# A change to a kernel

A Trainium2 kernel in Tile for eight cores. Each change is traced through the code before it is run; then its result is given, and at the end why.

## The inputs

From the reference program:

~~~python
kernel_name = 'mk_sandwich_d1_jaxref_r4_e464f4'
def setup_float32(seed: int=0):
    np.random.seed(seed)
    _w = jnp.asarray
    def _L0_attn_setup():
        import jax, jax.numpy as jnp
        import numpy as np
        EPS = 1e-06
        N_HEADS = 16
        def _stable_softmax(x):
            x_max = jax.lax.stop_gradient(jnp.max(x, axis=-1, keepdims=True))
            exp_x = jnp.exp(jnp.clip(x - x_max, -50.0, 50.0))
            return exp_x / (jnp.sum(exp_x, axis=-1, keepdims=True) + EPS)
        key = jax.random.key(0)
        k1, k2, k3 = jax.random.split(key, 3)
        B, S, D = (2, 512, 256)
        x = jax.random.normal(k1, (B, S, D), dtype=jnp.float32)
        Wqkv = jax.random.normal(k2, (3 * D, D), dtype=jnp.float32) * 0.02
        Wout = jax.random.normal(k3, (D, D), dtype=jnp.float32) * (0.02 / np.sqrt(2))
        return {'x': x, 'Wqkv': Wqkv, 'Wout': Wout}
    _L0_attn_in = _L0_attn_setup()
    def _L0_ffn_setup():
        import jax, jax.numpy as jnp
        import numpy as np
        D_IN, D_HID = (256, 1024)
        def _ternary(key, shape):
            return jax.random.randint(key, shape, -1, 2).astype(jnp.float32)
        def _tlin(x, w, s):
            return jnp.einsum('bsi,oi->bso', x, w) * s
        key = jax.random.key(0)
        ks = jax.random.split(key, 12)
        inv = lambda fan: 1.0 / np.sqrt(fan).astype(np.float32)
        return {'x': jax.random.normal(ks[0], (4, 512, D_IN), dtype=jnp.float32), 'w1_w': _ternary(ks[1], (D_HID, D_IN)), 'w1_s': jax.random.uniform(ks[2], (D_HID,), dtype=jnp.float32) * inv(D_IN), 'w2_w': _ternary(ks[3], (D_HID, D_IN)), 'w2_s': jax.random.uniform(ks[4], (D_HID,), dtype=jnp.float32) * inv(D_IN), 'h1_w': _ternary(ks[5], (D_HID, D_HID)), 'h1_s': jax.random.uniform(ks[6], (D_HID,), dtype=jnp.float32) * inv(D_HID), 'h2_w': _ternary(ks[7], (D_HID, D_HID)), 'h2_s': jax.random.uniform(ks[8], (D_HID,), dtype=jnp.float32) * inv(D_HID), 'w3_w': _ternary(ks[9], (D_IN, D_HID)), 'w3_s': jax.random.uniform(ks[10], (D_IN,), dtype=jnp.float32) * inv(D_HID)}
    _L0_ffn_in = _L0_ffn_setup()
    _d = {'L0_attn_x': _L0_attn_in['x'], 'L0_attn_Wqkv': _L0_attn_in['Wqkv'], 'L0_attn_Wout': _L0_attn_in['Wout'], 'L0_ffn_w1_w': _L0_ffn_in['w1_w'], 'L0_ffn_w1_s': _L0_ffn_in['w1_s'], 'L0_ffn_w2_w': _L0_ffn_in['w2_w'], 'L0_ffn_w2_s': _L0_ffn_in['w2_s'], 'L0_ffn_h1_w': _L0_ffn_in['h1_w'], 'L0_ffn_h1_s': _L0_ffn_in['h1_s'], 'L0_ffn_h2_w': _L0_ffn_in['h2_w'], 'L0_ffn_h2_s': _L0_ffn_in['h2_s'], 'L0_ffn_w3_w': _L0_ffn_in['w3_w'], 'L0_ffn_w3_s': _L0_ffn_in['w3_s']}
    _x0 = _d['L0_attn_x']
    _d['L0_attn_x'] = jax.random.normal(jax.random.fold_in(jax.random.key(0), 1), (4, 1024, 256), dtype=_x0.dtype)
    del _x0
    return _d
def setup_inputs():
    return {k: jnp.asarray(v).astype(jnp.bfloat16) for k, v in setup_float32(0).items()}
~~~

## The kernel

This version passes the check below.

~~~python
import contextlib
import concourse.bass as bass
import concourse.tile as tile
from concourse import mybir
from concourse.libnrt import PhysicalAddress, get_dma_mask_from_physical, logical_to_physical_core_id
BF = mybir.dt.bfloat16
F32 = mybir.dt.float32
ALU = mybir.AluOpType
ACT = mybir.ActivationFunctionType
PSUM = bass.MemoryType.PSUM
ET = mybir.EngineType
BLOCKS = ((0, 128), (128, 128), (256, 128), (384, 128))
AVN = 2
LAT = {"P": 200, "A": 200, "D": 150, "G": 80}
SWITCH = 1283
class Task:
    def __init__(self, eng, cost, deps, emit, prio, alloc=None, n=0, frees=()):
        self.eng, self.cost, self.deps, self.emit, self.prio = eng, cost, [d for d in deps if d is not None], emit, prio
        self.alloc, self.n, self.frees = alloc, n, frees
        self.end = None
    def ready(self):
        t = 0
        for d in self.deps:
            if d.end is None:
                return None
            same = d.eng == self.eng
            t = max(t, d.end + (0 if same and self.eng in "PA" else 130 if same else LAT[d.eng]))
        return t
class Scheduler:
    def __init__(self, start):
        self.tasks, self.free = [], {e: start for e in "PADG"}
        self.slots = {"s": [start] * 3, "m": [start] * 2}
        self.taken = {"s": 0, "m": 0}
        self.gelu = False
        self.cols = []
    def add(self, *a, **k):
        self.tasks.append(Task(*a, **k))
        return self.tasks[-1]
    def slot_time(self, kind, n):
        w, k = self.slots[kind], self.taken[kind]
        return max(w[(k + i) % len(w)] for i in range(n))
    def run(self):
        todo = {e: [t for t in self.tasks if t.eng == e] for e in "PADG"}
        exps = sum(t.prio == "exp" for t in todo["A"])
        spairs = sum(t.alloc == "s" for t in todo["P"])
        while any(todo.values()):
            best = None
            for e in "PADG":
                cands = []
                for t in todo[e]:
                    r = t.ready()
                    if r is None:
                        continue
                    pool = t.alloc
                    if pool == "m*":
                        pool = "m"
                        if spairs == 0 and self.slot_time("s", t.n) < self.slot_time("m", t.n):
                            pool = "s"
                    if pool:
                        r = max(r, self.slot_time(pool, t.n))
                    cands.append((max(r, self.free[e]), t, pool))
                if not cands:
                    continue
                if e == "A":
                    gel = [c for c in cands if c[1].prio == "gelu"]
                    other = [c for c in cands if c[1].prio != "gelu"]
                    if gel and other and not self.gelu:
                        starving = not any(t.prio >= 100 and t.ready() is not None for t in todo["P"])
                        cands = gel if starving else other
                    elif gel and other:
                        cands = gel
                first = min(c[0] for c in cands)
                pr = lambda c: (c[1].prio if not isinstance(c[1].prio, str) else 0, c[0])
                c = min((c for c in cands if c[0] <= first + (20 if e == "P" else 0)), key=pr)
                if best is None or c[0] < best[0][0]:
                    best = (c, e)
            assert best is not None, "no task can run"
            (start, t, pool), e = best
            if e == "A":
                g = t.prio == "gelu"
                if (g and not self.gelu) or (t.prio == "exp" and self.gelu):
                    start += SWITCH
                    self.gelu = g
                exps -= t.prio == "exp"
            t.end = start + t.cost
            self.free[e] = t.end
            if pool:
                w, k = self.slots[pool], self.taken[pool]
                t.held = [(pool, (k + i) % len(w)) for i in range(t.n)]
                for kind, i in t.held:
                    w[i] = 1 << 60
                self.taken[pool] += t.n
                spairs -= t.alloc == "s"
            t.pool = pool
            for owner, i in t.frees:
                kind, k = owner.held[i]
                self.slots[kind][k] = t.end + LAT[e]
            todo[e].remove(t)
            t.emit()
def input_shard_spec():
    return {"L0_attn_x": (("core_a", "core_b"), None, None)}
def kernel(tc, ins, outs):
    with contextlib.ExitStack() as es:
        Kernel(tc, ins, outs[0], es).run()
class Kernel:
    def __init__(self, tc, ins, out, es):
        self.tc, self.nc, self.ins, self.out, self.es = tc, tc.nc, ins, out, es
        pool = lambda **k: es.enter_context(tc.tile_pool(**k))
        self.cp = pool(name="const", bufs=1)
        self.wk = pool(name="work", bufs=2)
        self.pp = pool(name="pt", bufs=20)
        self.ps_s = pool(name="ps_s", bufs=3, space=PSUM)
        self.ps_m = pool(name="ps_m", bufs=2, space=PSUM)
    def run(self):
        self.loads()
        self.consts()
        self.main()
    def loads(self):
        nc, cp, ins = self.nc, self.cp, self.ins
        x = ins["L0_attn_x"][0, :, :]
        self.xs = xs = cp.tile([128, 8, 256], BF, name="xs")
        xv = x.rearrange("(h i p) d -> p i h d", h=2, p=128)
        for i in range(4):
            (nc.sync if i == 0 else nc.scalar).dma_start(out=xs[:, 2 * i:2 * i + 2, :], in_=xv[:, i, :, :])
        def wT(name, rows, cols):
            t = cp.tile([128, cols // 128, rows], BF, name=name + "T")
            nc.sync.dma_start_transpose(out=t[:], in_=ins[name][:, :])
            return t
        self.wqkvT = wT("L0_attn_Wqkv", 768, 256)
        srow = cp.tile([32, 128], BF, name="srow")
        nc.vector.memset(srow[:], 0.0)
        for i, n in enumerate(("w1", "w2", "h1", "h2")):
            nc.sync.dma_start(out=srow[8 * i:8 * i + 8, :], in_=ins[f"L0_ffn_{n}_s"][:].rearrange("(m p) -> m p", p=128))
        self.srow = srow
        self.s3 = cp.tile([128, 256], BF, name="s3")
        nc.sync.dma_start(out=self.s3[:], in_=ins["L0_ffn_w3_s"][:].unsqueeze(0).to_broadcast([128, 256]))
        self.woT = wT("L0_attn_Wout", 256, 256)
        self.raw = {}
        for n, r, c in (("w1", 1024, 256), ("w2", 1024, 256), ("h1", 1024, 1024), ("h2", 1024, 1024), ("w3", 256, 1024)):
            self.raw[n] = wT(f"L0_ffn_{n}_w", r, c)
        half = nc.sync.partition_id() % 2
        self.xo = []
        for b, (q0, nq) in enumerate(BLOCKS):
            t = cp.tile([128, 256], BF, name=f"xo{b}")
            nc.sync.dma_start(out=t[0:nq, :], in_=x[bass.ds(nc.sync.snap(half * 512 + q0), nq), :])
            self.xo.append(t)
        self.half = nc.tensor.snap(nc.tensor.partition_id() % 2)
    def consts(self):
        nc, cp = self.nc, self.cp
        warm = cp.tile([128, 1], F32, name="warm")
        self.ones = cp.tile([128, 256], BF, name="ones")
        nc.vector.memset(self.ones[:], 1.0)
        self.mhalf = cp.tile([128, 1], F32, name="mhalf")
        nc.gpsimd.memset(self.mhalf[:], -0.5)
        nc.scalar.activation(out=warm[:], in_=self.mhalf[:], func=ACT.Exp)
        self.ident = ident = cp.tile([128, 128], BF, name="ident")
        nc.gpsimd.memset(ident[:], 1.0)
        nc.gpsimd.affine_select(out=ident[:], in_=ident[:], compare_op=ALU.is_equal, fill=0.0, base=0, pattern=[[-1, 128]], channel_multiplier=1)
        msk = cp.tile([128, 4, 2], F32, name="msk")
        nc.gpsimd.memset(msk[:], 1.0)
        nc.gpsimd.affine_select(out=msk[:], in_=msk[:], compare_op=ALU.is_ge, fill=0.0, base=0, pattern=[[-32, 4], [-16, 2]], channel_multiplier=1)
        nc.gpsimd.affine_select(out=msk[:], in_=msk[:], compare_op=ALU.is_ge, fill=0.0, base=15, pattern=[[32, 4], [16, 2]], channel_multiplier=-1)
        self.m2 = m2 = cp.tile([128, 2], F32, name="m2")
        nc.gpsimd.tensor_tensor(out=msk[:, 0:2, :], in0=msk[:, 0:2, :], in1=msk[:, 2:4, :], op=ALU.add)
        nc.gpsimd.tensor_tensor(out=m2[:], in0=msk[:, 0, :], in1=msk[:, 1, :], op=ALU.add)
        self.KT = cp.tile([128, 2, 1024], BF, name="KT")
        self.Qm = cp.tile([128, 2, 2, 512], BF, name="Qm")
        self.V = cp.tile([128, 8, 16, 17], BF, name="V")
        nc.gpsimd.memset(self.V[:, :, :, 16:17], 1.0)
        self.xT = cp.tile([128, 2, 1024], BF, name="xT")
    def s_slot(self):
        return self.ps_s.tile([128, 2, 512], F32, name="s")
    def rstd(self, var, tag):
        n = var.shape[1]
        p = var.shape[0]
        r = self.wk.tile([128, n], F32, name="r" + tag, bufs=4)
        self.nc.vector.tensor_scalar(out=var, in0=var, scalar1=1e-5, scalar2=None, op0=ALU.add)
        self.nc.gpsimd.tensor_tensor(out=r[0:p, :], in0=var, in1=self.mhalf[0:p, :].to_broadcast([p, n]), op=ALU.pow)
        return r[0:p, :]
    def stats(self, src, tag):
        nc, wk = self.nc, self.wk
        p = src.shape[0]
        st = wk.tile([128, 6], F32, name="st" + tag)
        mv = wk.tile([128, 2], F32, name="mv" + tag)
        nc.vector.bn_stats(out=st[0:p, :], in_=src)
        nc.vector.bn_aggr(out=mv[0:p, :], in_=st[0:p, :])
        return mv[0:p, 0:1], self.rstd(mv[0:p, 1:2], tag)
    def p_stats(self, p):
        nc, wk = self.nc, self.wk
        mv = wk.tile([128, 2, 2], F32, name="mv1", bufs=4)
        sts = [wk.tile([128, 6], F32, name=f"st1{h}") for h in range(2)]
        for h in range(2):
            nc.vector.bn_stats(out=sts[h][:], in_=self.xs[:, 2 * p + h, :])
        for h in range(2):
            nc.vector.bn_aggr(out=mv[:, h, :], in_=sts[h][:])
        self.st1[p] = mv, self.rstd(mv[:, :, 1], "1")
    def p_norm(self, p):
        self.p_xn(p)
        self.p_turn(p)
    def p_xn(self, p):
        nc = self.nc
        mv, r = self.st1.pop(p)
        self.xn[p] = xn = self.wk.tile([128, 2, 256], BF, name="xn")
        for h in range(2):
            nc.vector.tensor_scalar(out=xn[:, h, :], in0=self.xs[:, 2 * p + h, :], scalar1=mv[:, h, 0:1], scalar2=r[:, h:h + 1], op0=ALU.subtract, op1=ALU.mult)
    def p_turn(self, p):
        pT = self.m_bank().bitcast(BF)[:, 0:512].rearrange("p (h d t) -> p h d t", h=2, d=2)
        for h in range(2):
            for d in range(2):
                self.nc.tensor.transpose(out=pT[:, h, d, :], in_=self.xn[p][:, h, d * 128:(d + 1) * 128], identity=self.ident[:])
        self.pT[p] = pT
    def xT_of(self, p, d):
        return self.xT[:, d, :].rearrange("p (h t) -> p h t", h=2)[:, :, p * 128:(p + 1) * 128]
    def p_xT(self, p):
        self.nc.vector.tensor_copy(out=self.xT[:].rearrange("p d (h t) -> p h d t", h=2)[:, :, :, p * 128:(p + 1) * 128], in_=self.pT.pop(p))
    def p_k(self, p, bank=None, evac=True):
        nc, W = self.nc, self.wqkvT
        self.pk[p] = pk = (self.m_bank() if bank is None else bank).rearrange("p (g h t) -> p g h t", g=2, h=2)
        for g in range(2):
            for d in range(2):
                nc.tensor.matmul(pk[:, g, :, :], lhsT=W[:, d, 256 + g * 128:256 + (g + 1) * 128], rhs=self.xT_of(p, d), start=d == 0, stop=d == 1)
        if evac:
            self.p_kev(p)
    def p_kev(self, p):
        o = self.KT[:, :, p * 256:(p + 1) * 256].rearrange("p g (h t) -> p g h t", h=2)
        if p == 0:
            self.nc.scalar.copy(out=o, in_=self.pk[p])
        else:
            self.nc.vector.tensor_copy(out=o, in_=self.pk[p])
    def p_q(self, q0, nq, bank=None, evac=True):
        nc, W = self.nc, self.wqkvT
        self.pq[q0] = pq = (self.m_bank() if bank is None else bank)[:, 0:2 * nq].rearrange("p (g t) -> p g t", g=2)
        for d in range(2):
            rhs = self.xT[:, d, bass.ds(self.half * 512 + q0, nq)]
            for g in range(2):
                nc.tensor.matmul(pq[:, g, :], lhsT=W[:, d, g * 128:(g + 1) * 128], rhs=rhs, start=d == 0 and g == 0, stop=d == 1, skip_group_check=True)
        if evac:
            self.p_qev(0)
    def p_qev(self, b):
        q0, nq = BLOCKS[b]
        self.nc.vector.tensor_tensor(out=self.Qm[:, :, :, q0:q0 + nq], in0=self.pq[q0].unsqueeze(2).to_broadcast([128, 2, 2, nq]),
                                     in1=self.m2[:].unsqueeze(1).unsqueeze(3).to_broadcast([128, 2, 2, nq]), op=ALU.mult)
    def p_v(self, p):
        nc = self.nc
        self.pv[p] = pv = self.m_bank().rearrange("p (t h d) -> p t h d", t=2, d=16)
        for h in range(2):
            for d in range(2):
                nc.tensor.matmul(pv[:, h, :, :], lhsT=self.xT[:, d, h * 512 + p * 128:h * 512 + (p + 1) * 128], rhs=self.wqkvT[:, d, 512:768], start=d == 0, stop=d == 1)
    def p_vev(self, p):
        self.nc.vector.tensor_copy(out=self.V[:, 2 * p:2 * p + 2, :, 0:16], in_=self.pv[p])
    def p_scales(self):
        self.psc = self.m_bank().bitcast(BF)[:, 0:32]
        self.nc.tensor.transpose(out=self.psc, in_=self.srow[:], identity=self.ident[0:32, 0:32])
    def p_scev(self):
        nc = self.nc
        nc.vector.tensor_copy(out=self.sc[:], in_=self.psc)
        nc.vector.tensor_scalar(out=self.sc[:, 8:16], in0=self.sc[:, 8:16], scalar1=0.5, scalar2=None, op0=ALU.mult)
    def s_pair(self, t):
        nc = self.nc
        b, kt, nk = self.periods[t]
        q0, nq = BLOCKS[b]
        ss = [self.s_slot(), self.s_slot()]
        for k in range(nk):
            for g in range(2):
                for j in range(4):
                    c = (k * 2 + g) * 2 * nq
                    nc.tensor.matmul(ss[j // 2][:, j % 2, c:c + 2 * nq], lhsT=self.KT[32 * j:32 * j + 32, g, (kt + k) * 128:(kt + k + 1) * 128],
                                     rhs=self.Qm[32 * j:32 * j + 32, g, :, q0:q0 + nq], start=True, stop=True)
        return ss
    def exp_unit(self, s):
        P = self.pp.tile([128, 2, 512], BF, name="P")
        self.nc.scalar.activation(out=P[:].rearrange("p a b -> p (a b)"), in_=s[:].rearrange("p a b -> p (a b)"), func=ACT.Exp, scale=0.25)
        return P
    def attention(self):
        add, nc = self.sch.add, self.nc
        P = {}
        exp_of, av_prev, group = {}, None, []
        for t, (b, kt, nk) in enumerate(self.periods):
            cell = {}
            def s_emit(t=t, cell=cell):
                cell["s"] = self.s_pair(t)
            sp = add("P", 480, self.need(b, kt, nk) + [self.last_s], s_emit, 0, alloc="s", n=2)
            self.last_s = sp
            es = []
            for h in range(2):
                def e_emit(t=t, h=h, cell=cell):
                    P[t, h] = self.exp_unit(cell["s"][h])
                es.append(add("A", 904, [sp, self.last_e], e_emit, "exp", frees=[(sp, h)]))
                self.last_e = es[-1]
            group.append((t, es))
            if len(group) == AVN or kt + nk == 8:
                items, group = group, []
                first = self.periods[items[0][0]][1] == 0
                cell = {}
                def av_emit(items=items, cell=cell):
                    cell["p"] = self.av_mm([(t, [P[t, 0], P[t, 1]]) for t, _ in items])
                deps = [e for _, es in items for e in es] + self.vneed(kt, nk)
                av = add("P", 420 * len(items) * nk, deps + [av_prev], av_emit, 30 if kt + nk < 8 else 5, alloc="m*", n=1)
                def ev_emit(b=b, first=first, cell=cell):
                    self.av_sum(b, first, cell["p"])
                ev = add("D", 350, [av, self.av_ev.get(b)], ev_emit, 1, frees=[(av, 0)])
                self.av_ev[b] = ev
                if kt + nk == 8:
                    self.post(b, ev)
    def av_mm(self, items):
        nc = self.nc
        b, kt0, nk = self.periods[items[0][0]]
        nq = BLOCKS[b][1]
        kts = len(items) * nk
        pa = self.m_bank()[0:nq, 0:272].rearrange("p (h d) -> p h d", d=17)
        first = True
        for t, Ps in items:
            _, kt, nk = self.periods[t]
            for k in range(nk):
                for j in range(4):
                    for g in range(2):
                        for i in range(2):
                            H, c = g * 8 + 2 * j + i, ((k * 2 + g) * 2 + i) * nq
                            nc.tensor.matmul(pa[:, H, :], lhsT=Ps[j // 2][:, j % 2, c:c + nq], rhs=self.V[:, kt + k, H, :],
                                             start=first, stop=kt + k == kt0 + kts - 1 and H == 15, skip_group_check=True)
                            first = False
        return pa
    def av_sum(self, b, first, pa):
        nc, nq = self.nc, BLOCKS[b][1]
        if first:
            self.av[b] = self.wk.tile([128, 16, 17], F32, name="av")[0:nq, :, :]
            nc.vector.tensor_copy(out=self.av[b], in_=pa)
        else:
            nc.vector.tensor_tensor(out=self.av[b], in0=pa, in1=self.av[b], op=ALU.add)
    def post(self, b, ev):
        add, nc, wk = self.sch.add, self.nc, self.wk
        q0, nq = BLOCKS[b]
        c = {}
        def norm():
            av = self.av[b]
            den = wk.tile([128, 16], F32, name="den")[0:nq, :]
            nc.vector.tensor_scalar(out=den, in0=av[:, :, 16], scalar1=1e-6, scalar2=None, op0=ALU.add)
            rden = wk.tile([128, 16], F32, name="rden")[0:nq, :]
            nc.vector.reciprocal(out=rden, in_=den)
            c["o"] = wk.tile([128, 256], BF, name="o")[0:nq, :]
            nc.vector.tensor_tensor(out=c["o"].rearrange("p (h d) -> p h d", d=16), in0=av[:, :, 0:16], in1=rden.unsqueeze(2).to_broadcast([nq, 16, 16]), op=ALU.mult)
        d1 = add("D", 840, [ev], norm, 0)
        def turn(src, dst, dep, bufs):
            def t1():
                c["pT"] = self.m_bank().bitcast(BF)[:, 0:2 * nq].rearrange("p (d t) -> p d t", d=2)
                for d in range(2):
                    nc.tensor.transpose(out=c["pT"][:, d, :], in_=c[src][:, d * 128:(d + 1) * 128], identity=self.ident[0:nq, 0:nq])
            p = add("P", 140, [dep], t1, 1, alloc="m*", n=1)
            def t2():
                c[dst] = wk.tile([128, 2, 128], BF, name=dst, bufs=bufs)[:, :, 0:nq]
                nc.vector.tensor_copy(out=c[dst], in_=c["pT"])
            return add("D", 200, [p], t2, 0, frees=[(p, 0)])
        d2 = turn("o", "oT", d1, 2)
        def proj():
            c["pa"] = self.m_bank()[0:nq, 0:256]
            for d in range(2):
                nc.tensor.matmul(c["pa"], lhsT=c["oT"][:, d, :], rhs=self.woT[:, d, :], start=d == 0, stop=d == 1)
        p2 = add("P", 262, [d2], proj, 1, alloc="m*", n=1)
        def evac():
            c["t"] = wk.tile([128, 256], F32, name="t2")[0:nq, :]
            nc.vector.tensor_copy(out=c["t"], in_=c["pa"])
        d3 = add("D", 331, [p2], evac, 0, frees=[(p2, 0)])
        def st2():
            c["s2"] = self.stats(c["t"], "2")
        d4 = add("D", 740, [d3], st2, 0)
        g4 = add("G", 660, [d4], lambda: None, 0)
        def resid():
            mu, r = c["s2"]
            nc.vector.tensor_scalar(out=c["t"], in0=c["t"], scalar1=mu, scalar2=r, op0=ALU.subtract, op1=ALU.mult)
            c["x1"] = wk.tile([128, 256], F32, name="x1", bufs=4)[0:nq, :]
            nc.vector.tensor_tensor(out=c["x1"], in0=c["t"], in1=self.xo[b][0:nq, :], op=ALU.add)
            c["s3"] = self.stats(c["x1"], "3")
        d5 = add("D", 1650, [g4], resid, 0)
        g5 = add("G", 660, [d5], lambda: None, 0)
        def ln():
            mu, r = c["s3"]
            c["xn"] = wk.tile([128, 256], BF, name="xn3")[0:nq, :]
            nc.vector.tensor_scalar(out=c["xn"], in0=c["x1"], scalar1=mu, scalar2=r, op0=ALU.subtract, op1=ALU.mult)
        d6 = add("D", 323, [g5], ln, 0)
        d7 = turn("xn", "x1T", d6, 4)
        self.ffn(b, c, d7)
    def ffn(self, b, c, x1t):
        add, nc, wk, R = self.sch.add, self.nc, self.wk, self.raw
        q0, nq = BLOCKS[b]
        last = b == len(BLOCKS) - 1
        base = 100 + 10 * b
        ns = 66 if nq == 128 else 35
        ev = lambda n: round((n * nq + 62) / 0.96)
        view = lambda p, m: p[:, 0:m * nq].rearrange("p (m t) -> p m t", t=nq)
        scale = lambda i, m0, m: self.sc[:, 8 * i + m0:8 * i + m0 + m].unsqueeze(2).to_broadcast([128, m, nq])
        sc12 = self.sc[:, 0:16].rearrange("p (w m) -> p w m", w=2)
        hs = []
        def tiles():
            c["hT"] = wk.tile([128, 8, 128], BF, name="hT")[:, :, 0:nq]
            c["z"] = wk.tile([128, 2, 8, 128], F32, name="z")[:, :, :, 0:nq]
            c["th"] = wk.tile([128, 8, 128], F32, name="th")[:, :, 0:nq]
        zs = []
        for q in range(4):
            def mm(q=q):
                if q == 0:
                    tiles()
                c["p", q] = view(self.m_bank(), 4).rearrange("p (w m) t -> p w m t", w=2)
                for w, Wt in enumerate((R["w1"], R["w2"])):
                    for mi in range(2):
                        m = q * 2 + mi
                        for d in range(2):
                            nc.tensor.matmul(c["p", q][:, w, mi, :], lhsT=Wt[:, d, m * 128:(m + 1) * 128], rhs=c["x1T"][:, d, :], start=d == 0, stop=d == 1)
            p = add("P", 8 * ns, [x1t], mm, base, alloc="m*", n=1)
            def evac(q=q):
                m = slice(q * 2, q * 2 + 2)
                nc.vector.tensor_tensor(out=c["z"][:, :, m, :], in0=c["p", q], in1=sc12[:, :, m].unsqueeze(3).to_broadcast([128, 2, 2, nq]), op=ALU.mult)
            zs.append(add("D", ev(4), [p], evac, 2, frees=[(p, 0)]))
            step = 1 if last else 2
            if (q + 1) % step == 0:
                m0, m1 = (q + 1 - step) * 2, (q + 1) * 2
                def tanh(m0=m0, m1=m1):
                    nc.scalar.activation(out=c["th"][:, m0:m1, :], in_=c["z"][:, 0, m0:m1, :], func=ACT.Tanh, scale=0.5)
                def mul(m0=m0, m1=m1):
                    nc.vector.tensor_tensor(out=c["z"][:, 1, m0:m1, :], in0=c["z"][:, 0, m0:m1, :], in1=c["z"][:, 1, m0:m1, :], op=ALU.mult)
                def gate(m0=m0, m1=m1):
                    nc.vector.scalar_tensor_tensor(out=c["hT"][:, m0:m1, :], in0=c["th"][:, m0:m1, :], scalar=1.0, in1=c["z"][:, 1, m0:m1, :], op0=ALU.add, op1=ALU.mult)
                a = add("A", round((m1 - m0) * nq * 0.833 + 93), zs[-step:], tanh, -1)
                d = add("D", ev(m1 - m0), zs[-step:], mul, 3)
                hs.append(add("D", ev(m1 - m0), [a, d], gate, 3))
        cur, cdeps = "hT", hs
        for li, Wt in enumerate((R["h1"], R["h2"])):
            key, pre = f"g{li}", f"pre{li}"
            def out_tiles(key=key, pre=pre):
                c[key] = wk.tile([128, 8, 128], BF, name=key)[:, :, 0:nq]
                c[pre] = wk.tile([128, 8, 128], F32, name=pre)[:, :, 0:nq]
            evs = []
            if last:
                prev = None
                for kq in range(4):
                    def mm(kq=kq, Wt=Wt, cur=cur, li=li, out_tiles=out_tiles):
                        if kq == 0:
                            out_tiles()
                            c["b", li] = [view(self.m_bank(), 4) for _ in range(2)]
                        for k in (2 * kq, 2 * kq + 1):
                            for m in range(8):
                                nc.tensor.matmul(c["b", li][m // 4][:, m % 4, :], lhsT=Wt[:, k, m * 128:(m + 1) * 128], rhs=c[cur][:, k, :],
                                                 start=k == 0 and m % 4 == 0, stop=k == 7, skip_group_check=True)
                    prev = add("P", 16 * ns, [cdeps[kq], prev], mm, base, **(dict(alloc="m*", n=2) if kq == 0 else {}))
                    if kq == 0:
                        owner = prev
                for q in range(4):
                    def evac(q=q, li=li, pre=pre):
                        m = 2 * q
                        nc.vector.tensor_tensor(out=c[pre][:, m:m + 2, :], in0=c["b", li][q // 2][:, m % 4:m % 4 + 2, :], in1=scale(2 + li, m, 2), op=ALU.mult)
                    evs.append([add("D", ev(2), [prev], evac, 2, frees=[(owner, q // 2)] if q % 2 else ())])
            else:
                for m2 in range(4):
                    def mm(m2=m2, Wt=Wt, cur=cur, out_tiles=out_tiles):
                        if m2 == 0:
                            out_tiles()
                        c["p", m2] = p = view(self.m_bank(), 2)
                        for m in range(2):
                            mm_ = m2 * 2 + m
                            for k in range(8):
                                nc.tensor.matmul(p[:, m, :], lhsT=Wt[:, k, mm_ * 128:(mm_ + 1) * 128], rhs=c[cur][:, k, :], start=k == 0, stop=k == 7)
                    p = add("P", 16 * ns, cdeps, mm, base + 1 + li, alloc="m*", n=1)
                    def evac(m2=m2, li=li, pre=pre):
                        nc.vector.tensor_tensor(out=c[pre][:, m2 * 2:m2 * 2 + 2, :], in0=c["p", m2], in1=scale(2 + li, m2 * 2, 2), op=ALU.mult)
                    evs.append(add("D", ev(2), [p], evac, 2, frees=[(p, 0)]))
                evs = [evs]
            cdeps = []
            n = len(evs)
            for i, e in enumerate(evs):
                def gelu(i=i, n=n, key=key, pre=pre):
                    m = slice(i * 8 // n, (i + 1) * 8 // n)
                    nc.scalar.activation(out=c[key][:, m, :], in_=c[pre][:, m, :], func=ACT.Gelu)
                cdeps.append(add("A", round(8 // n * nq * 0.833 + 93), e, gelu, "gelu"))
            cur = key
        def out():
            c["py"] = self.m_bank()[0:nq, 0:256]
            for k in range(8):
                nc.tensor.matmul(c["py"], lhsT=c[cur][:, k, :], rhs=R["w3"][:, k, :], start=k == 0, stop=k == 7)
        p = add("P", 1050, cdeps, out, base + 3, alloc="m*", n=1)
        def evac():
            c["t4"] = wk.tile([128, 256], F32, name="t4")[0:nq, :]
            nc.vector.tensor_tensor(out=c["t4"], in0=c["py"], in1=self.s3[0:nq, :], op=ALU.mult)
        d = add("D", 331, [p], evac, 0, frees=[(p, 0)])
        def st4():
            c["s4"] = self.stats(c["t4"], "4")
        d = add("D", 740, [d], st4, 4)
        g = add("G", 660, [d], lambda: None, 0)
        def fin():
            mu, r = c["s4"]
            nc.vector.tensor_scalar(out=c["t4"], in0=c["t4"], scalar1=mu, scalar2=r, op0=ALU.subtract, op1=ALU.mult)
            f = self.cp.tile([128, 256], BF, name=f"fin{b}")
            nc.vector.tensor_tensor(out=f[0:nq, :], in0=c["t4"], in1=c["x1"], op=ALU.add)
            self.send(b, f)
        add("D", 790, [g], fin, 4)
    def m_bank(self):
        if self.sch.pool == "s":
            return self.s_slot()[:, 0, :]
        return self.ps_m.tile([128, 512], F32, name="pm")[:]
    def main(self):
        nc = self.nc
        self.every = self.cp.tile([128, len(BLOCKS), 7, 256], BF, name="every")
        self.periods = [(b, kt, 128 // nq) for b, (_, nq) in enumerate(BLOCKS) for kt in range(0, 8, 128 // nq)]
        self.st1, self.pT, self.av, self.av_ev = {}, {}, {}, {}
        self.xn, self.pk, self.pq, self.pv = {}, {}, {}, {}
        self.cc = None
        self.last_s = self.last_e = None
        self.sch = sch = Scheduler(0)
        sch.pool = "m"
        warm = self.s_slot()
        def fill(k):
            for _ in range(k):
                nc.tensor.matmul(warm[:, 0, 0:256], lhsT=self.ones[:, 0:128], rhs=self.ones[:], start=True, stop=True)
        fill(16)
        self.p_stats(0)
        self.p_norm(0)
        self.p_stats(1)
        fill(5)
        self.p_xT(0)
        self.p_stats(2)
        self.p_k(0, self.s_slot()[:, 0, :])
        self.p_q(0, 128, self.s_slot()[:, 0, :])
        fill(4)
        self.p_norm(1)
        fill(4)
        self.p_xT(1)
        self.p_stats(3)
        nc.gpsimd.memset(self.every[:], 0.0)
        add = sch.add
        xts = {0: None, 1: None}
        self.kdone, self.vdone, self.qdone = {0: None}, {}, {0: None}
        for p in range(1, 4):
            if p > 1:
                xn = add("D", 512, [], lambda p=p: self.p_xn(p), 0)
                tt = add("P", 270, [xn], lambda p=p: self.p_turn(p), 2, alloc="m", n=1)
                xts[p] = add("D", 331, [tt], lambda p=p: self.p_xT(p), 0, frees=[(tt, 0)])
            k = add("P", 525, [xts[p]], lambda p=p: self.p_k(p, evac=False), 3, alloc="m", n=1)
            self.kdone[p] = add("D", 598, [k], lambda p=p: self.p_kev(p), 0, frees=[(k, 0)])
        for p in range(4):
            v = add("P", 525, [xts[p]], lambda p=p: self.p_v(p), 4 + p, alloc="m", n=1)
            self.vdone[p] = add("D", 598, [v], lambda p=p: self.p_vev(p), 0, frees=[(v, 0)])
        for b in range(1, len(BLOCKS)):
            q = add("P", 370, [xts[3], self.vdone[3]], lambda b=b: self.p_q(*BLOCKS[b], evac=False), 8 + b, alloc="m", n=1)
            self.qdone[b] = add("D", 602, [q], lambda b=b: self.p_qev(b), 1, frees=[(q, 0)])
        sc = add("P", 20, [self.vdone[3]], self.p_scales, 9, alloc="m", n=1)
        add("D", 300, [sc], self.p_scev, 1, frees=[(sc, 0)])
        self.sc = self.cp.tile([128, 32], F32, name="sc")
        self.attention()
        for t in sch.tasks:
            if t.alloc:
                t.emit = (lambda f=t.emit, t=t: (setattr(sch, "pool", t.pool), f()))
        sch.run()
    def need(self, b, kt, nk):
        return [self.kdone[(kt + nk - 1) // 2], self.qdone[b]]
    def vneed(self, kt, nk):
        return [self.vdone[(kt + nk - 1) // 2]]
    def send(self, b, fin):
        tc, nc, every = self.tc, self.nc, self.every
        if self.cc is None:
            self.cc = self.es.enter_context(tc.collective(replica_groups=[list(range(8))], shared_outs=[every[:]], sems=len(BLOCKS)))
            self.cc.wait_entry_barrier(synchronizes=[every[:]])
        cc = self.cc
        q0, nq = BLOCKS[b]
        for arm in tc.SwitchCoreId([ET.Pool], n=256):
            rank = arm.logical % 8
            chip = [logical_to_physical_core_id(arm.logical - rank + r, arm.node_id_4, trn_type="TRN2") for r in range(8)]
            if rank == 0:
                total = sum(get_dma_mask_from_physical(p, chip[0]).bit_count() for p in chip[1:])
                cc.wait_inc(cc.sems[b], total, acquire=[every[:, b, :, :]])
            else:
                to = PhysicalAddress.from_phys(chip[0])
                cc.remote_dma(every[0:nq, b, rank - 1, :], fin[0:nq, :], remote_sem=cc.sems[b], pid=to.pnc, routing_id=to.rid,
                              dma_engine_mask=get_dma_mask_from_physical(chip[rank], chip[0]))
        rows = self.out[:, :, :].flatten_outer_dims().rearrange("(r q) d -> q r d", r=8)[q0:q0 + nq, :, :]
        nc.scalar.dma_start(out=rows[:, 0, :], in_=fin[0:nq, :])
        nc.sync.dma_start(out=rows[:, 1:8, :], in_=every[0:nq, b, :, :])
~~~

## The check

Each version is built for the chip and then run in the instruction-level simulator with its race detector on. The run must end, and the outputs must be finite and agree with the reference within bounds. A version can fail by a data race, a semaphore race, a deadlock, NaN or inf, wrong values, a read of memory that it has not written, or a refusal by the build. The simulator fills memory that was never written with NaN and refuses most reads of bytes that still belong to an earlier tile. Tile gives a tile its slot at its first write; tiles of one tag take their slots in the order in which the code first writes them, while other ready work may be reordered; a deadlock over slots is found when the kernel is built. The race detector takes semaphore waits and drains, with what follows from them, as order. Queue order serves between TensorE's matmuls and transposes, except in the row-tile case below; on another engine it does not order a compute instruction's write after an earlier compute instruction's read, whatever the distance. It also counts as data races, when nothing orders them, two engines on one PSUM bank and 32-partition quadrant, reads included; two matmuls from different row tiles of one tiling mode into one bank and quadrant; and two Pool instructions in which different Q7 cores both read or both write the same 16 partitions, the cores being counted from each operand's start partition. A wait on an engine's compute instruction covers its earlier compute instructions. Most reads of SBUF or PSUM bytes last written under another tensor's name are refused, padding included.

## Change 1, to the kernel above

~~~diff
--- before.py
+++ after.py
@@ -113,7 +113,8 @@
         self.ps_m = pool(name="ps_m", bufs=2, space=PSUM)
     def run(self):
         self.loads()
-        self.consts()
+        with self.tc.manual_schedule(engines={ET.PE, ET.Activation, ET.DVE, ET.Pool}):
+            self.consts()
         self.main()
     def loads(self):
         nc, cp, ins = self.nc, self.cp, self.ins
@@ -166,7 +167,6 @@
         self.KT = cp.tile([128, 2, 1024], BF, name="KT")
         self.Qm = cp.tile([128, 2, 2, 512], BF, name="Qm")
         self.V = cp.tile([128, 8, 16, 17], BF, name="V")
-        nc.gpsimd.memset(self.V[:, :, :, 16:17], 1.0)
         self.xT = cp.tile([128, 2, 1024], BF, name="xT")
     def s_slot(self):
         return self.ps_s.tile([128, 2, 512], F32, name="s")
@@ -509,21 +509,20 @@
         def fill(k):
             for _ in range(k):
                 nc.tensor.matmul(warm[:, 0, 0:256], lhsT=self.ones[:, 0:128], rhs=self.ones[:], start=True, stop=True)
-        fill(16)
-        self.p_stats(0)
-        self.p_norm(0)
-        self.p_stats(1)
-        fill(5)
-        self.p_xT(0)
-        self.p_stats(2)
-        self.p_k(0, self.s_slot()[:, 0, :])
-        self.p_q(0, 128, self.s_slot()[:, 0, :])
-        fill(4)
-        self.p_norm(1)
-        fill(4)
-        self.p_xT(1)
-        self.p_stats(3)
-        nc.gpsimd.memset(self.every[:], 0.0)
+        with self.tc.manual_schedule(engines={ET.PE, ET.Activation, ET.DVE, ET.Pool}):
+            fill(18)
+            self.p_stats(0)
+            self.p_stats(1)
+            self.p_norm(0)
+            fill(2)
+            self.p_xT(0)
+            self.p_q(0, 128, self.s_slot()[:, 0, :])
+            self.p_k(0, self.s_slot()[:, 0, :])
+            self.p_norm(1)
+            self.p_stats(2)
+            self.p_xT(1)
+            self.p_stats(3)
+            nc.gpsimd.memset(self.V[:, :, :, 16:17], 1.0)
         add = sch.add
         xts = {0: None, 1: None}
         self.kdone, self.vdone, self.qdone = {0: None}, {}, {0: None}
~~~

### Trace

1. The diff, in its order.
 - `run`: `self.consts()` now sits in `tc.manual_schedule` over PE, Activation, DVE and Pool. It touches `warm`, `ones`, `mhalf`, `ident`, `msk` and `m2`.
 - `consts`: the Pool memset of `V[:, :, :, 16:17]` is removed.
 - `main`: the prologue is wrapped in the same context. Fills go from 16+5+4+4 to 18+2, `p_stats(1)` moves before `p_norm(0)`, `p_q` before `p_k`, and `p_stats(2)` after `p_norm(1)`. It touches tags `s`, `pm`, `mv1`, `st10`, `st11`, `r1` and `xn`.
 - `main`: the V memset reappears at the end of the prologue.
 - `main`: `nc.gpsimd.memset(self.every[:], 0.0)` is removed and no line adds it back.

2. `consts` in code order. Does each read follow its write? `ones` is written by DVE, and `mhalf` by Pool before ACT reads it with `func=ACT.Exp`. `ident` gets a memset, then `affine_select`. `msk` gets a memset, two selects and an add of halves; `m2` is then written from `msk[:, 0, :]` and `msk[:, 1, :]`. Every producer stands before its consumer, so keeping this order on each queue creates no backward wait. The Pool operands all start at partition 0, so a given core serves the same partitions in each instruction. The inner behaviour of `manual_schedule` is not printed; only the orders it could fix can be checked.

3. PSUM tag `s`, 3 buffers of `[128, 2, 512]` F32, which is 2 banks each. First writes are `warm` (slot 0) in `fill(18)`, the bank for `p_q` (slot 1) and the bank for `p_k` (slot 2). Can one of them wait for a slot released only by later code? Three tiles take three slots, and the last use of `warm` is `fill(2)`, before both. The first `s_pair` takes slots 0 and 1, whose users (`fill`, `p_qev(0)`) stand earlier. No cycle arises. Banks in all: 3·2 + 2 = 8, unchanged.

4. PSUM tag `pm`, 2 buffers. `p_turn(0)` takes slot 0 and `p_turn(1)` slot 1. Their readers are `p_xT(0)` and `p_xT(1)`, both inside the block. The next `pm` user is a scheduled task and reuses slot 0 after `p_xT(0)`. This closes on the `self.pT.pop(p)` copy that stands before it.

5. SBUF tags. `mv1` and `r1` have 4 buffers and are allotted in the order p = 0, 1, 2, 3; exactly four are taken. `st10` and `st11` have 2 buffers each: p=2 reuses the slot of p=0, whose reader `bn_aggr` was issued long before. `xn` has 2 buffers: p=0 and p=1 here, while p=2 comes in a task and waits for the transposes of p=0. Does `p_norm(0)` find `st1[0]`? Yes, `p_stats(0)` stores it, and `st1[1]`, `st1[2]` and `st1[3]` are stored before their `pop`.

6. Same-engine order on DVE: `bn_aggr` writes `mv`, and `tensor_scalar` in `rstd` updates it. Pool then runs `pow`, and `p_xn` reads `r` as a pointer scalar. DVE order alone gives no data visibility, but these tiles all carry recorded accesses from which Tile draws its semaphores, and the context names engines for ordering rather than opening a critical section. No wait is written by hand in either version, so no explicit wait is lost.

7. `p_q` before `p_k`. `p_q(0, 128, ...)` reads `xT[:, d, half*512 + 0 .. +128]`. The writer `p_xT(0)` fills tokens 0..127 and 512..639, for `half` 0 or 1 alike, so the bytes are written. `p_k(0)` reads both pieces. `p_xT(1)` writes 128..255 and 640..767 afterwards; a whole-tile dependence through the dynamic slice only makes DVE wait on an already issued PE read. `p_qev(0)` reads `m2`, made in step 2. `p_kev(0)` writes `KT[:, :, 0:256]` on ACT before the first `s_pair`. PSUM: q is in slot 1 and k in slot 2, in different banks, so the DVE and ACT evacuations do not share a bank.

8. `V[:, :, :, 16:17]`. Its first reader is `av_mm`, with `rhs=self.V[:, kt + k, H, :]`, issued from `sch.run()` after the prologue. The memset stands before it and `p_vev` writes columns 0:16 only. All 17 columns are therefore written before the first AV matmul. On Pool the memset's neighbours are the `pow` instructions, from partition 0 and on other bytes.

9. `every`, `[128, 4, 7, 256]` BF. Who writes it now? A search of the printed code leaves one writer: `cc.remote_dma(every[0:nq, b, rank - 1, :], fin[0:nq, :], ...)`. It runs in the arms with `rank != 0`, and its target is `PhysicalAddress.from_phys(chip[0])`, so the bytes land in rank 0's SBUF. Rank 0 runs only `cc.wait_inc(...)` with `acquire=[every[:, b, :, :]]`.
 For b=0 on rank 0: ranks 1..7 fill slices 0..6 of block 0, and the wait takes the total. The read is covered. b=1, 2 and 3 go the same way.
 For b=0 on rank 1: its remote write leaves for rank 0's slice 0. Nothing sends to rank 1, because every sender uses `chip[0]`. Its own `every` stays as it was at start.

10. Is the reader limited to rank 0? The line is `nc.sync.dma_start(out=rows[:, 1:8, :], in_=every[0:nq, b, :, :])`. It stands after the `for arm in tc.SwitchCoreId` loop, at the indentation of the function body, with no condition on rank. Every core executes it for b = 0..3. With the memset gone, ranks 1 to 7 read 7·256 BF values on each of 128 partitions that no instruction on any core has written there. The simulator holds such bytes as NaN.

11. Can another line fill them? `wait_entry_barrier(synchronizes=[every[:]])` and `shared_outs=[every[:]]` name the tile, but nothing printed makes them store data. Whether the builder already objects to the missing local write is not printed. `shared_outs=[every[:]]` and `acquire=[every[:, b, :, :]]` name the tile before the read, so a plain complaint of an unwritten tile at build is not likely.

12. Weighing. The reordered prologue holds in slots, banks and producers. The removed memset of `every` leaves seven of eight cores with an unconditional read of never-written SBUF, on every schedule. The refused read is met at the `sync` DMA of the first block sent, before the NaN in the output could be judged. The forecast is a failure by reading unwritten memory; NaN in an output is the nearest alternative, and a refusal at build follows it.

Verdict before the run: it reads memory that it has not written, or goes out of bounds (chance of passing: 4 in 100).

### Result

The version read memory that it had not written, or went out of bounds.

~~~text
concourse.bass_interp.WorkerFailure: Worker process crashed during simulation: 2 (exit code 1), 3 (exit code 1), 4 (exit code 1), 5 (exit code 1), 6 (exit code 1), 7 (exit code 1), 8 (exit code 1)
Worker 2 raised RuntimeError: Attempt to read data for sbuf tensor every_171 (id: 30) accessed memory that's uninitialized
(The other workers' errors are in this exception's `raised`, and on stderr.)
~~~

## Trying a fix

Steps 9 and 10 found this fault. Worker 2 names tensor `every_171`; workers 2 to 8, whose other errors are left out, are likely ranks 1 to 7. A repair must write `every` locally before the entry barrier; restoring its removed Pool memset after the prologue does so.

~~~diff
--- before.py
+++ after.py
@@ -524,4 +524,5 @@
             self.p_stats(3)
             nc.gpsimd.memset(self.V[:, :, :, 16:17], 1.0)
+        nc.gpsimd.memset(self.every[:], 0.0)
         add = sch.add
         xts = {0: None, 1: None}
~~~

The memset writes all of `every` on every core, and the collective's opening with `shared_outs=[every[:]]` and its entry barrier stand between it and the remote writes, as in the passing kernel. It adds no tile, so the space totals stay. The main remaining risk is a second fault, which the crash could have hidden. Steps 2 to 8 found none in slots, banks or producers, so a pass is likely. Chance of passing: 88 in 100.

The patched version passed the check.

The run confirms that the restored memset gives the refused read written bytes, the read itself staying in place, and that the rest of the change passes with it; the patched version was not run on a chip. It cures the fault and gives up only the removal of that memset. "A repair must write `every` locally" is too strong: confining the `sync` read to rank 0 is another place, untested, and it would leave `rows[:, 1:8, :]` of the other ranks' `out` unwritten. That workers 2 to 8 are ranks 1 to 7 is a guess.

## Why change 1 failed

The deciding rule comes from the check: SBUF that was never written may as a rule not be read by a plain DMA, on any core. Before the change, the Pool memset gave every core's own `every` zeros, and `wait_entry_barrier(synchronizes=[every[:]])` stood between it and the remote writes. The message names only the tensor, but the `sync` DMA is the only printed instruction that reads `every`; that it was the one for b=0 is likely.

On a chip, ranks 1 to 7 would copy leftover SBUF bytes into `rows[:, 1:8, :]` of their own `out`. Whether anyone uses those rows outside rank 0 is not printed, so harm is unclear.

The trace in hindsight. Steps 9 and 10 decided it, and they hold. The result settles step 11's doubt: neither `shared_outs` nor `wait_entry_barrier` filled the bytes, and the build did not object, since simulation began. Steps 2 and 6 rested on the unprinted inner behaviour of `manual_schedule`, step 6 by taking it to order engines rather than open a critical section. The patched version keeps the reordered prologue and `manual_schedule` and passes, so those doubts are closed in the simulator. Step 6's sentence that no wait is written by hand holds for the prologue only: `send` calls `wait_entry_barrier` and `wait_inc`, in both versions alike. The trace named no second fault, and none showed.

To carry over. When a change removes a fill of a buffer that remote DMAs also write, check for each rank who writes its own copy before every read, especially reads placed after a per-rank Switch that all cores execute.
